# A change to a kernel

A Trainium2 kernel in Tile for eight cores. Each change is traced through the code before it is run; then its result is given, and at the end why.

## The inputs

From the reference program:

~~~python
kernel_name = 'mk_adj_resnorm_d4_adj_256_89f9fb'
~~~

The reference program's inputs, by name, type and shape, before any split over the cores:

~~~text
x: bfloat16 [16, 1024, 256]
adj: bfloat16 [16, 1024, 1024]
L0_gnn_W_q: bfloat16 [256, 256]
L0_gnn_W_k: bfloat16 [256, 256]
L0_gnn_W_v: bfloat16 [256, 256]
L0_gnn_W_e: bfloat16 [8, 1]
L0_gnn_W_o: bfloat16 [256, 256]
L1_gnn_gamma: bfloat16 [256]
L1_gnn_beta: bfloat16 [256]
L1_gnn_W_self: bfloat16 [256, 256]
L1_gnn_W_neigh: bfloat16 [256, 256]
L2_gnn_W_rel: bfloat16 [256, 256]
L2_gnn_b_rel: bfloat16 [256]
L2_gnn_W_root: bfloat16 [256, 256]
L2_gnn_ln_gamma: bfloat16 [256]
L2_gnn_ln_beta: bfloat16 [256]
L3_gnn_eps: bfloat16 [1]
L3_gnn_W1: bfloat16 [256, 512]
L3_gnn_b1: bfloat16 [512]
L3_gnn_W2: bfloat16 [512, 256]
L3_gnn_b2: bfloat16 [256]
~~~

## The kernel

This version passes the check below.

~~~python
from collections import deque
from contextlib import ExitStack
import concourse.bass as bass
from concourse import mybir
from concourse.masks import make_identity
BF = mybir.dt.bfloat16
F32 = mybir.dt.float32
I32 = mybir.dt.int32
ACT = mybir.ActivationFunctionType
ALU = mybir.AluOpType
PSUM = bass.MemoryType.PSUM
BIG = 1e30
EPS = 1e-5
NB, T, D, H, HD = 2, 8, 256, 8, 32
IB = 256
DVE_HEADS = ((), ())
def input_shard_spec():
    ax = ("core_a", "core_b", "hbm")
    return {"x": (ax, None, None), "adj": (ax, None, None)}
def kernel(tc, ins, outs):
    with ExitStack() as es:
        _body(tc, tc.nc, ins, outs, es)
def _body(tc, nc, ins, outs, es):
    nc.scalar.preload_act_table_set("natural_log_exp_and_others")
    const = es.enter_context(tc.tile_pool(name="const", bufs=1))
    sb = es.enter_context(tc.tile_pool(name="sb", bufs=2))
    small = es.enter_context(tc.tile_pool(name="small", bufs=4))
    ps_ = es.enter_context(tc.tile_pool(name="ps", bufs=1, space=PSUM))
    def bank(shape, dt, tag="mm"):
        return ps_.tile(shape, dt, name=tag, tag=tag, bufs={"sc": 5, "mm": 3}[tag])
    xnat = [const.tile([128, T, D], BF, name=f"x0_{b}") for b in range(NB)]
    nat = {}
    def load_x(b):
        nc.sync.dma_start(out=xnat[b][:], in_=ins["x"][b].rearrange("(p t) f -> p t f", t=T))
    def load_adj(b, c):
        nat[b, c] = sb.tile([128, 2, 1024], BF, name="nat", tag="nat", bufs=3)
        nc.sync.dma_start(out=nat[b, c][:], in_=ins["adj"][b].rearrange("(p t) j -> p t j", t=T)[:, 2 * c : 2 * c + 2, :])
    def load_w(name, kt, cols, eng, temp=False):
        w = sb.tile([128, kt, cols], BF, name="P", tag="P", bufs=8) if temp else const.tile([128, kt, cols], BF, name="w_" + name)
        eng.dma_start(out=w[:], in_=ins[name].rearrange("(k p) o -> p k o", p=128))
        return w
    load_x(0)
    we_b = const.tile([128, H], BF, name="we_b")
    nc.scalar.dma_start(out=we_b[:], in_=ins["L0_gnn_W_e"].rearrange("h o -> (o h)").partition_broadcast(128))
    wk, wq = (load_w("L0_gnn_W_" + c, 2, D, nc.scalar, True) for c in "kq")
    load_adj(0, 0)
    wv = load_w("L0_gnn_W_v", 2, D, nc.scalar, True)
    load_adj(0, 1)
    wo = load_w("L0_gnn_W_o", 2, D, nc.sync, True)
    load_adj(0, 2)
    warm = sb.tile([128, 512], BF, name="P", tag="P", bufs=8)
    nc.gpsimd.memset(warm[:], 0.0)
    ident = const.tile([128, 128], BF, name="ident")
    make_identity(nc, ident[:])
    pow2 = const.tile([128, H], F32, name="pow2")
    for h in range(H):
        nc.gpsimd.memset(pow2[:, h : h + 1], float(1 << h))
    eps_t = const.tile([128, 1], F32, name="eps_t")
    nc.gpsimd.memset(eps_t[:], EPS)
    vx = [const.tile([128, T, H, HD + 1], BF, name=f"vx{b}") for b in range(NB)]
    for b in range(NB):
        nc.gpsimd.memset(vx[b][:, :, :, HD : HD + 1], 1.0)
    wef = const.tile([128, H], F32, name="wef")
    neg = const.tile([128, H], F32, name="neg")
    sgn = const.tile([128, H], F32, name="sgn")
    mask = const.tile([128, 1], F32, name="mask")
    maski = const.tile([128, 1], I32, name="maski")
    diag = const.tile([128, H, 128], BF, name="diag")
    def edge_weights():
        nc.vector.tensor_copy(out=wef[:], in_=we_b[:])
        nc.vector.tensor_scalar(out=neg[:], in0=wef[:], scalar1=0.0, scalar2=None, op0=ALU.is_lt)
        nc.vector.tensor_scalar(out=sgn[:], in0=neg[:], scalar1=-2.0, scalar2=1.0, op0=ALU.mult, op1=ALU.add)
        nc.vector.tensor_tensor(out=neg[:], in0=neg[:], in1=pow2[:], op=ALU.mult)
        nc.vector.reduce_sum(out=mask[:], in_=neg[:], axis=mybir.AxisListType.X)
        nc.vector.tensor_copy(out=maski[:], in_=mask[:])
        nc.vector.tensor_tensor(out=wef[:], in0=wef[:], in1=sgn[:], op=ALU.mult)
        nc.vector.tensor_scalar(out=wef[:], in0=wef[:], scalar1=1e-20, scalar2=None, op0=ALU.max)
        nc.vector.tensor_tensor(out=wef[:], in0=wef[:], in1=sgn[:], op=ALU.mult)
        for h in range(H):
            nc.vector.tensor_scalar(out=diag[:, h, :], in0=ident[:], scalar1=wef[:, h : h + 1], scalar2=None, op0=ALU.mult)
    def signs(eng, heads):
        v = eng.value_load(maski[0:1, 0:1], min_val=0, max_val=255)
        return {h: eng.snap((v >> h) & 1, min_val=0, max_val=1) for h in heads}
    wT = {}
    def w_transpose(nm, w, eng, tag="sc"):
        ps = bank([128, 2, D], BF, tag)
        for kt in range(2):
            for ot in range(2):
                nc.tensor.transpose(ps[:, kt, ot * 128 : (ot + 1) * 128], w[:, ot, kt * 128 : (kt + 1) * 128], ident[:])
        wT[nm] = const.tile([128, 2, D], BF, name=f"wT{nm}")
        eng(out=wT[nm][:], in_=ps[:])
    adjT = [const.tile([128, T, 1024], BF, name=f"adjT{b}") for b in range(NB)]
    qT = [const.tile([128, 2, 1024], BF, name=f"qT{b}") for b in range(NB)]
    kT = [const.tile([128, 2, 1024], BF, name=f"kT{b}") for b in range(NB)]
    s_in = [const.tile([128, T], F32, name=f"s_in{b}") for b in range(NB)]
    s_out = [const.tile([128, T], F32, name=f"s_out{b}") for b in range(NB)]
    apn = {}
    for b in range(NB):
        nc.gpsimd.memset(s_out[b][:], 0.0)
    xT = [None] * NB
    def cp(e, out, in_):
        (nc.scalar.copy if e == "A" else nc.vector.tensor_copy)(out=out, in_=in_)
    def x_transpose(b, tag, e):
        xT[b] = sb.tile([128, 2, 1024], BF, name="xT", tag="xT", bufs=1)
        for f in range(2):
            ps = bank([128, 1024], BF, tag)
            for t in range(T):
                nc.tensor.transpose(ps[:, t * 128 : (t + 1) * 128], xnat[b][:, t, f * 128 : (f + 1) * 128], ident[:])
            cp(e[f], xT[b][:, f, :], ps[:])
    def proj(b, nm, hg, ih, tag, e):
        dst = (qT if nm == "q" else kT)[b]
        ps = bank([128, 512], F32, tag)
        sl = slice(ih * 512, (ih + 1) * 512)
        for k in range(2):
            nc.tensor.matmul(ps[:], wT[nm][:, k, hg * 128 : (hg + 1) * 128], xT[b][:, k, sl], start=(k == 0), stop=(k == 1))
        if nm == "k":
            cp(e, dst[:, hg, sl], ps[:])
        elif e == "A":
            nc.scalar.mul(out=dst[:, hg, sl], in_=ps[:], mul=HD**-0.5)
        else:
            nc.vector.tensor_scalar(out=dst[:, hg, sl], in0=ps[:], scalar1=HD**-0.5, scalar2=None, op0=ALU.mult)
    def vproj(b, j2, tag, e):
        ps = bank([128, 2, D], F32, tag)
        for u in range(2):
            for k in range(2):
                jt = j2 * 2 + u
                nc.tensor.matmul(ps[:, u, :], xT[b][:, k, jt * 128 : (jt + 1) * 128], wT["v"][:, k, :], start=(k == 0), stop=(k == 1))
        cp(e, vx[b][:, j2 * 2 : j2 * 2 + 2, :, 0:HD], ps[:].rearrange("p u (h d) -> p u h d", d=HD))
    def adj_T(b, c, u, tag, e):
        ps = bank([128, T, 128], BF, tag)
        for tj in range(T):
            nc.tensor.transpose(ps[:, tj, :], nat[b, c][:, u, bass.DynSlice(tj, 128, T)], ident[:])
        t = 2 * c + u
        cp(e, adjT[b][:, :, t * 128 : (t + 1) * 128], ps[:])
    def adj_mask(b, c, u, pool_an):
        if u == 0:
            apn[b, c] = sb.tile([128, 2, T, IB], BF, name="apn", tag="apn", bufs=2)
        src = adjT[b][:, :, (2 * c + u) * 128 : (2 * c + u + 1) * 128]
        us = slice(u * 128, (u + 1) * 128)
        m = sb.tile([128, T, 128], BF, name="msk", tag="msk", bufs=2)
        nc.vector.tensor_scalar(out=m[:], in0=src, scalar1=0.0, scalar2=-BIG, op0=ALU.is_equal, op1=ALU.mult)
        nc.vector.tensor_tensor(out=apn[b, c][:, 0, :, us], in0=src, in1=m[:], op=ALU.add)
        (nc.gpsimd if pool_an else nc.vector).tensor_tensor(out=apn[b, c][:, 1, :, us], in0=src, in1=m[:], op=ALU.subtract)
    def pool_sum(dst, src, n, length):
        t = sb.tile([128, 1024], F32, name="tree", tag="tree", bufs=1)
        v = t[:, 0 : n * length // 2].rearrange("p (n l) -> p n l", n=n)
        half = length // 2
        nc.gpsimd.tensor_tensor(out=v, in0=src[:, :, 0:half], in1=src[:, :, half:length], op=ALU.add)
        while half > 2:
            half //= 2
            nc.gpsimd.tensor_tensor(out=v[:, :, 0:half], in0=v[:, :, 0:half], in1=v[:, :, half : 2 * half], op=ALU.add)
        nc.gpsimd.tensor_tensor(out=dst, in0=v[:, :, 0], in1=v[:, :, 1], op=ALU.add)
    def degrees(b, c):
        pool_sum(s_in[b][:, 2 * c : 2 * c + 2], nat[b, c][:], 2, 1024)
        z = small.tile([128, T], F32, name="dg", tag="dg")
        pool_sum(z[:], adjT[b][:, :, c * 256 : (c + 1) * 256], T, 256)
        nc.gpsimd.tensor_tensor(out=s_out[b][:], in0=z[:], in1=s_out[b][:], op=ALU.add)
    def inv_sqrt(dst, sg, n):
        z = small.tile([128, n], F32, name="z", tag=f"z{n}")
        nc.vector.tensor_scalar(out=z[:], in0=dst, scalar1=0.0, scalar2=None, op0=ALU.is_equal)
        nc.vector.tensor_tensor(out=dst, in0=dst, in1=z[:], op=ALU.add)
        nc.vector.tensor_scalar(out=z[:], in0=z[:], scalar1=-sg, scalar2=sg, op0=ALU.mult, op1=ALU.add)
        yield
        nc.scalar.activation(out=dst, in_=dst, func=ACT.Ln)
        nc.scalar.activation(out=dst, in_=dst, func=ACT.Exp, scale=-0.5)
        yield
        nc.vector.tensor_tensor(out=dst, in0=dst, in1=z[:], op=ALU.mult)
    att = {}
    rs = [const.tile([128, 4, 2, 2, 4], F32, name=f"rs{b}") for b in range(NB)]
    def attention(b):
        pend = deque()
        def av(n):
            while len(pend) > n:
                ib, hg, jp, r, p, acc = pend.popleft()
                for u in range(2):
                    for it in range(2):
                        first = jp == 0 and u == 0 and r == 0 and it == 0
                        last = jp == 3 and u == 1 and r == 3 and it == 1
                        if first:
                            acc.append(bank([128, 2, 4, HD + 1], F32, "mm"))
                        nc.tensor.matmul(acc[0][:, it, r, :], p[:, u, it * 128 : (it + 1) * 128], vx[b][:, jp * 2 + u, hg * 4 + r, :],
                                         start=first, stop=last, skip_group_check=True)
                if jp == 3 and r == 3:
                    w = rs[b][:, ib, hg, :, :]
                    nc.vector.reciprocal(out=w, in_=acc[0][:, :, :, HD])
                    nc.vector.tensor_tensor(out=att[b, ib][:, :, hg * 128 : (hg + 1) * 128].rearrange("p t (h d) -> p t h d", d=HD),
                                            in0=acc[0][:, :, :, 0:HD], in1=w.unsqueeze(3).to_broadcast([128, 2, 4, HD]), op=ALU.mult)
        for ib in range(4):
            isl = slice(ib * IB, (ib + 1) * IB)
            att[b, ib] = sb.tile([128, 2, D], BF, name="att", tag="att", bufs=3)
            for hg in range(2):
                acc = []
                for jp in range(4):
                    j0 = jp * 2
                    lag = len(pend)
                    sc = [None] * 4
                    def bias(r, sel):
                        return apn[b, ib][:, bass.ds(sel[hg * 4 + r], 1), j0 : j0 + 2, :].rearrange("p o j i -> p (o j) i")
                    for r in range(4):
                        sc[r] = bank([128, 2, IB], F32, "sc")
                        if r not in DVE_HEADS[b]:
                            nc.tensor.matmul(sc[r][:], diag[:, hg * 4 + r, :], bias(r, sel_pe), start=True, stop=False, skip_group_check=True)
                        if r < 3:
                            lag -= 1
                            av(max(lag, 2))
                    for u in range(2):
                        for r in range(4):
                            nc.tensor.matmul(sc[r][:, u, :], kT[b][32 * r : 32 * r + 32, hg, (j0 + u) * 128 : (j0 + u + 1) * 128],
                                             qT[b][32 * r : 32 * r + 32, hg, isl], start=(u == 0 and r in DVE_HEADS[b]), stop=(u == 1),
                                             tile_position=(32 * r, 0), skip_group_check=True)
                    av(2)
                    for r in range(4):
                        h = hg * 4 + r
                        if r in DVE_HEADS[b]:
                            nc.vector.scalar_tensor_tensor(out=sc[r][:], in0=bias(r, sel_dve), scalar=wef[:, h : h + 1], in1=sc[r][:], op0=ALU.mult, op1=ALU.add)
                    for r in range(4):
                        p = sb.tile([128, 2, IB], BF, name="P", tag="P", bufs=8)
                        nc.scalar.activation(out=p[:], in_=sc[r][:], func=ACT.Exp)
                        pend.append((ib, hg, jp, r, p, acc))
                    yield
        av(0)
        yield
    def ln(y, xo, xh=None):
        n = 2 if xh is None else 4
        st = small.tile([128, 2, 6], F32, name="st", tag="st")
        mv = small.tile([128, 2, 2], F32, name="mv", tag="mv")
        ve = small.tile([128, 4], F32, name="ve", tag="ve")
        nmr = small.tile([128, 2], F32, name="nmr", tag="nmr")
        for u in range(2):
            nc.vector.bn_stats(out=st[:, u, :], in_=y[:, u, :])
            nc.vector.bn_aggr(out=mv[:, u, :], in_=st[:, u, :])
        nc.vector.tensor_scalar(out=ve[:, 0:2], in0=mv[:, :, 1], scalar1=EPS, scalar2=None, op0=ALU.add)
        if xh is not None:
            nc.vector.reciprocal(out=ve[:, 2:4], in_=ve[:, 0:2])
            nc.vector.tensor_tensor(out=ve[:, 2:4], in0=ve[:, 2:4], in1=mv[:, :, 1], op=ALU.mult)
            nc.vector.tensor_scalar(out=ve[:, 2:4], in0=ve[:, 2:4], scalar1=EPS, scalar2=None, op0=ALU.add)
        yield
        nc.scalar.activation(out=ve[:, 0:n], in_=ve[:, 0:n], func=ACT.Ln)
        nc.scalar.activation(out=ve[:, 0:n], in_=ve[:, 0:n], func=ACT.Exp, scale=-0.5)
        yield
        nc.vector.scalar_tensor_tensor(out=nmr[:], in0=mv[:, :, 0], scalar=-1.0, in1=ve[:, 0:2], op0=ALU.mult, op1=ALU.mult)
        for u in range(2):
            nc.vector.tensor_scalar(out=xo[:, u, :], in0=y[:, u, :], scalar1=ve[:, u : u + 1], scalar2=nmr[:, u : u + 1], op0=ALU.mult, op1=ALU.add)
        if xh is not None:
            for u in range(2):
                nc.vector.tensor_scalar(out=xh[:, u, :], in0=xo[:, u, :], scalar1=ve[:, 2 + u : 3 + u], scalar2=None, op0=ALU.mult)
    class Lazy(dict):
        def __init__(self, tag, shape, bufs):
            self.tag, self.shape, self.bufs = tag, shape, bufs
        def __missing__(self, b):
            self[b] = sb.tile(self.shape, BF, name=self.tag, tag=self.tag, bufs=self.bufs)
            return self[b]
    xs = Lazy("xs", [128, T, D], 2)
    hT = Lazy("hT", [128, 2, 1024], 2)
    us = [Lazy("us", [128, T, D], 3) for _ in range(2)]
    W = {}
    done = set()
    chains = []
    def start(ch):
        next(ch)
        chains.append(ch)
    def tsl(c):
        return slice(2 * c, 2 * c + 2)
    def new(tag, dt, bufs):
        return sb.tile([128, 2, D], dt, name=tag, tag=tag, bufs=bufs)
    def to_T(b, c, src, g, be, e):
        ps = bank([128, 2, 256], BF)
        for f in range(2):
            for u in range(2):
                nc.tensor.transpose(ps[:, f, u * 128 : (u + 1) * 128], src[:, u, f * 128 : (f + 1) * 128], ident[:])
        for f in range(2):
            dst = hT[b][:, f, c * 256 : (c + 1) * 256]
            if e == "A":
                nc.scalar.activation(out=dst, in_=ps[:, f, :], func=ACT.Identity, scale=g[:, f : f + 1], bias=be[:, f : f + 1])
            else:
                nc.vector.tensor_scalar(out=dst, in0=ps[:, f, :], scalar1=g[:, f : f + 1], scalar2=be[:, f : f + 1], op0=ALU.mult, op1=ALU.add)
    def weight_mm(ps, b, c, w, start=True, stop=True):
        for u in range(2):
            t = 2 * c + u
            for k in range(2):
                nc.tensor.matmul(ps[:, u, :], hT[b][:, k, t * 128 : (t + 1) * 128], w[:, k, :], start=start and k == 0, stop=stop and k == 1)
    def post(b, c):
        ps = bank([128, 2, 256], BF)
        for f in range(2):
            for u in range(2):
                nc.tensor.transpose(ps[:, f, u * 128 : (u + 1) * 128], att[b, c][:, u, f * 128 : (f + 1) * 128], ident[:])
        aT = sb.tile([128, 2, 256], BF, name="aT", tag="aT")
        nc.vector.tensor_copy(out=aT[:], in_=ps[:])
        isq = inv_sqrt(s_in[b][:, 2 * c : 2 * c + 2], 1.0, 2)
        next(isq)
        yield -0.3
        ps = bank([128, 2, D], F32)
        for u in range(2):
            for k in range(2):
                nc.tensor.matmul(ps[:, u, :], aT[:, k, u * 128 : (u + 1) * 128], wT["o"][:, k, :], start=(k == 0), stop=(k == 1))
        y, xh = new("y", F32, 3), new("xh", BF, 3)
        nc.vector.tensor_tensor(out=y[:], in0=ps[:], in1=xnat[b][:, tsl(c), :], op=ALU.add)
        next(isq)
        l = ln(y, xs[b][:, tsl(c), :], xh)
        next(l)
        yield -0.55
        yield -0.01
        next(l)
        next(isq, None)
        yield -0.05
        next(l, None)
        yield -0.05
        to_T(b, c, xh, W["g1"], W["be1"], "D")
        yield -0.3
        ps = bank([128, 2, D], F32)
        weight_mm(ps, b, c, W["wn"])
        for u in range(2):
            t = 2 * c + u
            nc.vector.tensor_scalar(out=us[0][b][:, t, :], in0=ps[:, u, :], scalar1=s_in[b][:, t : t + 1], scalar2=None, op0=ALU.mult)
        done.add(("post", b, c))
        yield -0.55
    def chain1(b, c, ps, w):
        for u in range(2):
            t = 2 * c + u
            nc.vector.scalar_tensor_tensor(out=w[:, u, :], in0=ps[:, u, :], scalar=s_out[b][:, t : t + 1], in1=w[:, u, :], op0=ALU.mult, op1=ALU.add)
        yield
        yield
        a = new("a", F32, 2)
        nc.scalar.activation(out=a[:], in_=w[:], func=ACT.Abs)
        nc.scalar.activation(out=a[:], in_=a[:], func=ACT.Exp, scale=-1.0)
        nc.scalar.activation(out=a[:], in_=a[:], func=ACT.Ln, bias=1.0)
        nc.vector.scalar_tensor_tensor(out=w[:], in0=w[:], scalar=0.0, in1=xs[b][:, tsl(c), :], op0=ALU.max, op1=ALU.add)
        yield
        y, xh = new("y", F32, 3), new("xh", BF, 3)
        nc.vector.tensor_tensor(out=y[:], in0=w[:], in1=a[:], op=ALU.add)
        l = ln(y, xs[b][:, tsl(c), :], xh)
        next(l)
        yield
        yield
        next(l)
        yield
        next(l, None)
        yield
        to_T(b, c, xh, W["g2"], W["be2"], "A")
        yield
        ps = bank([128, 2, D], F32)
        weight_mm(ps, b, c, W["wrel"])
        nc.scalar.copy(out=us[1][b][:, tsl(c), :], in_=ps[:])
        done.add(("l1", b, c))
    def chain2(b, c, ps):
        y, xx = new("y", F32, 3), new("xx", BF, 2)
        nc.vector.tensor_scalar(out=xx[:], in0=xs[b][:, tsl(c), :], scalar1=2.0, scalar2=None, op0=ALU.mult)
        nc.vector.scalar_tensor_tensor(out=y[:], in0=ps[:], scalar=0.0, in1=xx[:], op0=ALU.max, op1=ALU.add)
        l = ln(y, xs[b][:, tsl(c), :])
        next(l)
        yield
        yield
        next(l)
        yield
        next(l, None)
        done.add(("l2", b, c))
    def chain3(b, c, ps):
        y = new("y", F32, 3)
        nc.vector.tensor_tensor(out=y[:], in0=ps[:], in1=xs[b][:, tsl(c), :], op=ALU.add)
        l = ln(y, xs[b][:, tsl(c), :])
        next(l)
        yield
        yield
        next(l)
        yield
        next(l, None)
        done.add(("l3", b, c))
        if c % 2 == 1:
            gather(b, c // 2)
    def all_done(*key):
        return all(key + (c,) in done for c in range(4))
    def layers(b):
        while not all_done("post", b):
            yield 0
        isq = inv_sqrt(s_out[b][:], -1.0, T)
        next(isq)
        yield -0.05
        next(isq)
        yield -0.05
        next(isq, None)
        for c in range(4):
            w = new("w", F32, 4)
            ps = bank([128, 2, D], F32)
            weight_mm(ps, b, c, W["wsum"])
            nc.scalar.copy(out=w[:], in_=ps[:])
            yield 0.55
            ps = bank([128, 2, D], F32)
            for u in range(2):
                t = 2 * c + u
                for jt in range(T):
                    nc.tensor.matmul(ps[:, u, :], adjT[b][:, jt, t * 128 : (t + 1) * 128], us[0][b][:, jt, :], start=(jt == 0), stop=(jt == T - 1))
                if u == 1:
                    start(chain1(b, c, ps, w))
                yield 1.05
        while not all_done("l1", b):
            yield 0
        for c in range(4):
            ps = bank([128, 2, D], F32)
            for u in range(2):
                t = 2 * c + u
                nc.tensor.matmul(ps[:, u, :], one_row[:], W["brel"][:], start=True, stop=False)
                for k in range(2):
                    nc.tensor.matmul(ps[:, u, :], hT[b][:, k, t * 128 : (t + 1) * 128], W["wroot"][:, k, :], start=False, stop=False)
                for jt in range(T):
                    nc.tensor.matmul(ps[:, u, :], adjT[b][:, jt, t * 128 : (t + 1) * 128], us[1][b][:, jt, :], start=False, stop=(jt == T - 1))
                if u == 1:
                    start(chain2(b, c, ps))
                yield 1.45
        while not all_done("l2", b):
            yield 0
        x3 = xs[b]
        h3 = sb.tile([128, 2, 1024], BF, name="h3", tag="xT", bufs=1)
        hid = {}
        def agg(ih, f):
            ps = bank([128, 512], F32)
            for jt in range(T):
                nc.tensor.matmul(ps[:], x3[:, jt, f * 128 : (f + 1) * 128], adjT[b][:, jt, ih * 512 : (ih + 1) * 512], start=(jt == 0), stop=False)
                if jt == 3:
                    yield 1.05
            for u in range(4):
                nc.tensor.matmul(ps[:, u * 128 : (u + 1) * 128], x3[:, ih * 4 + u, f * 128 : (f + 1) * 128], W["eident"][:], start=False, stop=(u == 3))
            cp("AD"[f], h3[:, f, ih * 512 : (ih + 1) * 512], ps[:])
            yield 1.35
        def hidden(ih, m):
            if m == 0:
                hid[ih] = sb.tile([128, 4, 512], BF, name="hid", tag="hid", bufs=1)
            isl = slice(ih * 512, (ih + 1) * 512)
            ps = bank([128, 512], F32)
            for k in range(2):
                nc.tensor.matmul(ps[:], W["w1"][:, k, m * 128 : (m + 1) * 128], h3[:, k, isl], start=(k == 0), stop=(k == 1))
            if m % 2 == 0:
                nc.scalar.activation(out=hid[ih][:, m, :], in_=ps[:], func=ACT.Relu, bias=W["b1"][:, m : m + 1])
            else:
                nc.vector.tensor_scalar(out=hid[ih][:, m, :], in0=ps[:], scalar1=W["b1"][:, m : m + 1], scalar2=0.0, op0=ALU.add, op1=ALU.max)
        def final(c):
            ps = bank([128, 2, D], F32)
            for u in range(2):
                nc.tensor.matmul(ps[:, u, :], one_row[:], W["b2"][:], start=True, stop=False)
                for m in range(4):
                    nc.tensor.matmul(ps[:, u, :], hid[c // 2][:, m, ((2 * c + u) % 4) * 128 : ((2 * c + u) % 4 + 1) * 128], W["w2"][:, m, :], start=False, stop=(m == 3))
            start(chain3(b, c, ps))
        for args in ((0, 0), (0, 1), (1, 0)):
            yield from agg(*args)
        for m in range(4):
            hidden(0, m)
            yield 0.55
        yield from agg(1, 1)
        for c in range(2):
            final(c)
            yield 1.3
        for m in range(4):
            hidden(1, m)
            yield 0.55
        for c in range(2, 4):
            final(c)
            yield 1.3
    dst = outs[0].rearrange("(r b) (p t) f -> b p r (t f)", b=NB, t=T)
    def gather(b, hf):
        ev = sb.tile([128, 8, 4 * D], BF, name="ev", tag="ev", bufs=1)
        with tc.collective(replica_groups=[list(range(8))], shared_outs=[ev[:]], sems=1) as cc:
            (recv,) = cc.sems
            n = cc.remote_dma_broadcast_einops(ev[:], xs[b][:, hf * 4 : hf * 4 + 4, :].rearrange("p t f -> p (t f)"), remote_sem=recv, repeat="R p f -> S p R f")
            cc.wait_inc(recv, n, acquire=[ev[:]])
        for q in range(2):
            nc.sync.dma_start(out=dst[b][:, 4 * q : 4 * q + 4, hf * 4 * D : (hf + 1) * 4 * D], in_=ev[:, 4 * q : 4 * q + 4, :])
    one_row = const.tile([128, 128], BF, name="one_row")
    def load_rest():
        load_x(1)
        W["wn"], W["ws"] = load_w("L1_gnn_W_neigh", 2, D, nc.gpsimd), load_w("L1_gnn_W_self", 2, D, nc.gpsimd)
        def load_vec(name, kt):
            v = const.tile([128, kt], BF, name="v_" + name)
            nc.gpsimd.dma_start(out=v[:], in_=ins[name].rearrange("(k p) -> p k", p=128))
            vf = const.tile([128, kt], F32, name="vf_" + name)
            nc.gpsimd.tensor_copy(out=vf[:], in_=v[:])
            return vf
        W["g1"], W["be1"] = load_vec("L1_gnn_gamma", 2), load_vec("L1_gnn_beta", 2)
        W["wsum"] = const.tile([128, 2, D], BF, name="wsum")
        nc.gpsimd.tensor_tensor(out=W["wsum"][:], in0=W["ws"][:], in1=W["wn"][:], op=ALU.add)
        W["wrel"], W["wroot"] = load_w("L2_gnn_W_rel", 2, D, nc.gpsimd), load_w("L2_gnn_W_root", 2, D, nc.gpsimd)
        W["w1"], W["w2"] = load_w("L3_gnn_W1", 2, 512, nc.gpsimd), load_w("L3_gnn_W2", 4, D, nc.gpsimd)
        W["g2"], W["be2"] = load_vec("L2_gnn_ln_gamma", 2), load_vec("L2_gnn_ln_beta", 2)
        W["b1"] = load_vec("L3_gnn_b1", 4)
        for key, name in (("b2", "L3_gnn_b2"), ("brel", "L2_gnn_b_rel")):
            W[key] = const.tile([128, D], BF, name=key)
            nc.gpsimd.memset(W[key][:], 0.0)
            nc.gpsimd.dma_start(out=W[key][0:1, :], in_=ins[name][:].unsqueeze(0))
        nc.gpsimd.memset(one_row[:], 0.0)
        nc.gpsimd.memset(one_row[0:1, :], 1.0)
        epsb = const.tile([128, 1], BF, name="epsb")
        nc.gpsimd.dma_start(out=epsb[:], in_=ins["L3_gnn_eps"][:].partition_broadcast(128))
        eps1 = const.tile([128, 1], F32, name="eps1")
        nc.gpsimd.tensor_scalar(out=eps1[:], in0=epsb[:], scalar1=1.0, scalar2=None, op0=ALU.add)
        W["eident"] = const.tile([128, 128], BF, name="eident")
        nc.gpsimd.tensor_scalar(out=W["eident"][:], in0=ident[:], scalar1=eps1[:], scalar2=None, op0=ALU.mult)
    es.enter_context(tc.manual_schedule(engines={mybir.EngineType.PE, mybir.EngineType.Activation, mybir.EngineType.DVE, mybir.EngineType.Pool}))
    for _ in range(11):
        ps = bank([128, 512], F32, "mm")
        nc.tensor.matmul(ps[:], warm[:, 0:128], warm[:], start=True, stop=True)
    edge_weights()
    x_transpose(0, "sc", "DA")
    w_transpose("k", wk, nc.scalar.copy)
    w_transpose("q", wq, nc.vector.tensor_copy)
    proj(0, "k", 0, 0, "sc", "A")
    proj(0, "q", 0, 0, "sc", "D")
    for u in range(2):
        adj_T(0, 0, u, "sc", "A")
        adj_mask(0, 0, u, False)
    proj(0, "k", 0, 1, "sc", "A")
    w_transpose("v", wv, nc.scalar.copy)
    sel_pe = signs(nc.tensor, range(H))
    dve_h = set(DVE_HEADS[0]) | set(DVE_HEADS[1])
    sel_dve = signs(nc.vector, [h for h in range(H) if h % 4 in dve_h])
    vproj(0, 0, "mm", "A")
    vproj(0, 1, "mm", "A")
    proj(0, "q", 1, 0, "mm", "D")
    proj(0, "k", 1, 0, "mm", "A")
    vproj(0, 2, "mm", "A")
    vproj(0, 3, "mm", "D")
    proj(0, "k", 1, 1, "mm", "D")
    degrees(0, 0)
    load_rest()
    load_adj(0, 3)
    def after(step, gen):
        while state["step"] < step:
            yield 0
        yield from gen
    def unit(cost, fn, *a):
        fn(*a)
        yield cost
    def prep_chunk(b, c):
        for u in range(2):
            adj_T(b, c, u, "mm", "D")
            yield 0.55
            adj_mask(b, c, u, False)
            if u:
                degrees(b, c)
                n = 4 * b + c + 3
                if n < 8:
                    load_adj(n // 4, n % 4)
            yield 0.05
    def rest0():
        yield from unit(0.55, proj, 0, "q", 0, 1, "mm", "D")
        yield from unit(0.55, proj, 0, "q", 1, 1, "mm", "D")
        yield from unit(0.3, w_transpose, "o", wo, nc.vector.tensor_copy, "mm")
    def prep_x1():
        yield from unit(1.05, x_transpose, 1, "mm", "DD")
        for nm in "kq":
            for hg in range(2):
                for ih in range(2):
                    yield from unit(0.55, proj, 1, nm, hg, ih, "mm", "D")
        for j2 in range(4):
            yield from unit(0.55, vproj, 1, j2, "mm", "D")
    state = {"step": 0}
    tasks = [after(8 * (4 * b + c - 1), prep_chunk(b, c)) for b in range(NB) for c in range(4) if b + c] + [rest0()]
    tasks += [after(8 * (4 * b + c + 1) + 2, post(b, c)) for b in range(NB) for c in range(4)]
    tasks += [after(6, prep_x1()), layers(0), layers(1)]
    def tick(budget):
        for ch in list(chains):
            if next(ch, "end") == "end":
                chains.remove(ch)
        left = budget
        for t in list(tasks):
            while left > 0:
                c = next(t, None)
                if c is None:
                    tasks.remove(t)
                    break
                left -= abs(c)
                if c <= 0:
                    break
        return left
    credit = 0.0
    for b in range(NB):
        for g, _ in enumerate(attention(b)):
            state["step"] = 32 * b + min(g + 1, 32)
            credit = min(credit + (0.7, 1.3)[b], 1.6)
            credit = tick(credit)
    state["step"] = 100
    while tasks or chains:
        tick(1.0)
~~~

## The check

Each version is built for the chip and then run in the instruction-level simulator with its race detector on. The run must end, and the outputs must be finite and agree with the reference within bounds. A version can fail by a data race, a semaphore race, a deadlock, NaN or inf, wrong values, a read of memory that it has not written, or a refusal by the build. The simulator fills memory that was never written with NaN and refuses most reads of bytes that still belong to an earlier tile. Tile gives a tile its slot at its first write; tiles of one tag take their slots in the order in which the code first writes them, while other ready work may be reordered; a deadlock over slots is found when the kernel is built.

## Change 1, to the kernel above

~~~diff
--- before.py
+++ after.py
@@ -406,7 +406,7 @@
                 if u == 1:
                     start(chain2(b, c, ps))
                 yield 1.45
-        while not all_done("l2", b):
+        while not (all_done("l2", b) and (b == 0 or all_done("l3", 0))):
             yield 0
         x3 = xs[b]
         h3 = sb.tile([128, 2, 1024], BF, name="h3", tag="xT", bufs=1)
@@ -492,7 +492,9 @@
         nc.gpsimd.tensor_scalar(out=eps1[:], in0=epsb[:], scalar1=1.0, scalar2=None, op0=ALU.add)
         W["eident"] = const.tile([128, 128], BF, name="eident")
         nc.gpsimd.tensor_scalar(out=W["eident"][:], in0=ident[:], scalar1=eps1[:], scalar2=None, op0=ALU.mult)
-    es.enter_context(tc.manual_schedule(engines={mybir.EngineType.PE, mybir.EngineType.Activation, mybir.EngineType.DVE, mybir.EngineType.Pool}))
+    E = mybir.EngineType
+    order = ExitStack()
+    order.enter_context(tc.manual_schedule(engines={E.PE, E.Activation, E.DVE, E.Pool}))
     for _ in range(11):
         ps = bank([128, 512], F32, "mm")
         nc.tensor.matmul(ps[:], warm[:, 0:128], warm[:], start=True, stop=True)
@@ -553,7 +555,7 @@
     state = {"step": 0}
     tasks = [after(8 * (4 * b + c - 1), prep_chunk(b, c)) for b in range(NB) for c in range(4) if b + c] + [rest0()]
     tasks += [after(8 * (4 * b + c + 1) + 2, post(b, c)) for b in range(NB) for c in range(4)]
-    tasks += [after(6, prep_x1()), layers(0), layers(1)]
+    tasks += [after(6, prep_x1()), layers(0)]
     def tick(budget):
         for ch in list(chains):
             if next(ch, "end") == "end":
@@ -576,5 +578,8 @@
             credit = min(credit + (0.7, 1.3)[b], 1.6)
             credit = tick(credit)
     state["step"] = 100
-    while tasks or chains:
-        tick(1.0)
+    order.close()
+    with tc.manual_schedule(engines={E.PE}):
+        tasks.insert(0, layers(1))
+        while tasks or chains:
+            tick(0.5)
~~~

### Trace

1. The hunks in diff order:
   - Hunk 1: the guard before `x3 = xs[b]` now also holds `layers(1)` until `all_done("l3", 0)`. It touches `h3` (tag `xT`, bufs=1), `hid` (bufs=1) and `ev` (bufs=1).
   - Hunk 2: `manual_schedule` moves from `es` into its own stack `order`. `E` is an alias.
   - Hunk 3: `layers(1)` leaves the task list used during attention.
   - Hunk 4: after attention `order` closes. A PE-only manual schedule opens, `layers(1)` goes to the front of the list, and the budget falls from 1.0 to 0.5. Tags affected by the new interleaving include `mm`, `y`, `xh`, `w`, `a`, `xx`, `us`, `hT`, `xT`, `hid`, `ev` and the small tags. No shape or index changes.

2. Names and context. `E` and `order` collide with nothing printed. The pools stay in `es`, so closing `order` frees no tile. `sel_pe` is read only in `attention`, which is exhausted before `order.close()`. No operand changes engine or memory.

3. Can the Python loop spin for ever? `layers(1)` at the front yields 0 until `all_done("post", 1)`. In `tick`, `c <= 0` breaks to the next task with 0.5 left, so the posts and `layers(0)` run. `state["step"]` is 100, above every `after` bound. The new guard waits on `l3` of b=0, which needs only `layers(0)` and its chains. At the guard `layers(1)` costs 0, so `layers(0)` gets a piece each tick. Nothing in `layers(0)` waits on batch 1. The loop ends.

4. What can deadlock once ACT, DVE and Pool are free? Tiles of a tag are first written in code order, and PE keeps code order. The earliest unissued instruction has only earlier producers. It can stall for a slot only if more tiles of its tag are live in code order than the tag has slots. The test is therefore the live count of each tag in the new code order.

5. `xT`, one slot: `xT[0]`, `xT[1]`, `h3` of b=0, `h3` of b=1. With `layers(1)` in front, could `h3` of b=1 be written while `hidden(1, m)` of b=0 still reads the older one? `hidden` precedes `final(2)` and `final(3)`, and chain3 adds `("l3", 0, 3)` only after those. The `all_done("l3", 0)` line closes it. The same line puts the b=0 `hid` tiles, last read in `final(3)`, before those of b=1. `prep_x1` and `proj` read `xT[1]` before b=1 attention.

6. `us`, three slots for four tiles: `us[0][0]`, `us[0][1]`, `us[1][0]`, `us[1][1]`. The fourth is written at the end of `chain1(1, 0)`, so layer 1 of b=0 must have read `us[0][0]` by then. `post(0, 3)` starts at step 34 and needs about eight ticks, so `layers(0)` starts near step 44. Its 10.6 cost units at up to 1.3 per step, shared with posts and `prep_chunk`, end around step 55 to 58. `layers(1)` starts only after step 64 and all of `post(1, c)`. The release comes first, with margin.

7. `mm`, three banks. `layers(1)` can hold one between u=0 and u=1; a paused `layers(0)` can hold another (`agg` at `jt == 3`, or between its own u values). Posts, `to_T` and chain bodies allocate a bank and read it out before any yield. The peak is two held and one transient, which is three.

8. `y`, three slots. chain1 writes `y` on its third tick after starting and last reads it on the sixth. In the tail, layer 1 costs 0.55, 1.05, 1.05, each exhausting 0.5, so starts are three ticks apart. Chains advance in list order, so the older chain finishes its `y` before the next writes one: one live. chain2 and chain3 hold `y` from start to the third tick after. chain2 starts are two ticks apart: two live.

9. Do two layers together exceed three? While `layers(1)` waits for `l1`, `layers(0)` adds two chain2 tiles, or two from `final(0)` and `final(1)`; with the single chain1 tile that is three. While `layers(1)` waits for `l2`, say its last chain2 starts at tick S. Its predecessor, from S-2, ends in the chain pass of S+1, before `layers(0)` runs. One plus the chain3 pair is again three. The pairs for c=0,1 and c=2,3 are separated by four `hidden` ticks.

10. Posts against the same tag. `post(1, 3)` writes `y` on its second tail tick, while `layers(0)` may have two chain2 tiles: three. `post(1, 2)` starts at step 58 and reaches its last `y` read about five ticks later, near step 63, unless a negative credit skips a tick. An overlap reaching four would need it delayed several ticks. That margin is the narrowest found; the smaller tail budget slows starts without slowing chains, which helps.

11. Other tags. `xh` is first written at the end of `ln` and read the next tick or, in a post, on its next step. `a` lives one tick of two slots. `w` is live about five ticks at one per three ticks: two of four. `xx` is read in the step that writes it. `mv` and `ve` follow `y`, at most three of four. `hT` and `xs` have one tile per batch and two slots.

12. PSUM bits. Within a bank the u=0 group finishes before u=1 sets `start`, and `first_mm` clears bits without touching data, as the Trainium skill's PSUM page says. Within each of the two regions PE remains in manual order, so groups cannot interleave differently there. Bank conflicts of PE against freed ACT and DVE are ordered by the dependencies on the tile.

13. Collectives. With Pool free, can the gathers swap? `ev` has one slot and its writes keep code order. Hunk 1 places both b=0 gathers before any b=1 chain3, since `gather(0, 1)` is called in the same step that adds `("l3", 0, 3)`. `cc.wait_inc(recv, n, acquire=[ev[:]])` precedes the stores. All eight cores run the same program. How `tc.collective` signals readiness is not printed; the operands and waits themselves are unchanged.

14. Values. chain3 overwrites `xs[0]` while `agg` reads it as `x3`, but all four `agg` calls for that batch precede... this is wrong as stated: `final(0)` follows all four `agg` calls, so the corrected fact is that every `x3` read comes first. Arithmetic is unchanged by the reorder.

15. Weighing. No live count above its slots follows from the lines. The riskiest new access is the write of `h3` for b=1 into the single `xT` slot while `layers(1)` has priority; `all_done("l3", 0)` closes it. The residual risk is a slot deadlock on `y`, then an unseen collective rule under the freed Pool order. The forecast is a pass.

Verdict before the run: it passes the check (chance of passing: 73 in 100).

### Result

The version passed the check.

## Why change 1 passed

A near version deadlocked:

~~~text
concourse.bass_interp.DeadlockException: Deadlock detected!
Tile h3_4879 (needed by I-4893, InstTensorCopy from kernel.py::102) is waiting for a slot of tag 'xT' of pool 'sb' (bufs=1); all of that tag's slots are held by h3_4382.
Tile mm_4908 (needed by I-4909, InstMatmult from kernel.py::417) is waiting for a slot of tag 'mm' (without tag= or offset=, a tile's tag is its name) of pool 'ps' (bufs=3); all of that tag's slots are held by mm_4871, mm_4880, mm_4894.
If the tiles on a line above must be live at the same time, raise bufs= for their tag or give some of them another tag.
[cut]
~~~

From that version to this one:

~~~diff
--- before.py
+++ after.py
@@ -407,5 +407,5 @@
                     start(chain2(b, c, ps))
                 yield 1.45
-        while not all_done("l2", b):
+        while not (all_done("l2", b) and (b == 0 or all_done("l3", 0))):
             yield 0
         x3 = xs[b]
~~~

The easiest place to break is tag `xT` with `bufs=1`: `h3` of b=1 takes the slot of `h3` of b=0. PE keeps code order, so if `layers(1)` writes its `agg` matmuls before the last `hidden` of b=0, the reads that free the slot sit behind them.

The near version lacked `(b == 0 or all_done("l3", 0))`. Its message shows `h3_4879` waiting on `h3_4382`. The ids fit `agg`: after `mm_4880` come twelve matmuls (eight plus four), then the copy I-4893; after `mm_4894`, twelve more and a copy, then `mm_4908` and I-4909, the third `agg`. By that count `mm_4880` and `mm_4894` wait for copies into the unplaced `h3`. `mm_4871` holds the third; its owner is not settled by the printed lines. PE stops at I-4909. Only the `hidden` matmuls read `h3`, and PE has issued all that is written before I-4909, so a slot still held by `h3_4382` means that b=0 reads are written behind it. The code allows this: each `agg` piece of `layers(1)` costs at least 1.05 of a 0.5 budget, so `layers(0)`, later in the list, gets nothing meanwhile.

With the guard, `("l3", 0, 3)` is added only after `final(3)`, which follows every `hidden` of b=0, so all reads of the old `h3` precede the new write in code order. The rule is the message's slot wait plus code-order PE. The near version is a build-time deadlock; neither version was run on a chip.

The trace in hindsight. Step 5 decided it: it names the one-slot `xT`, the read in `hidden(1, m)` and the guard, which is the very line the near version lacked. The recount agrees: y is written on tick three and last read on tick six, layer 1 costs 4 × 2.65 = 10.6, and the `mm` peak is three. Step 14 corrects its own opening. Step 6 rests on estimated steps (44, 55 to 58), step 10 on an estimated margin, and step 13 on unprinted collective code. The pass settles, for the build and simulator, the doubts over `y` slots and the freed Pool order; it settles nothing about the chip.

To carry over. When a batch's layers are moved ahead of another's in code order while PE stays in that order, check each single-slot tag they share: no PE read of the old tile may be written behind PE work that waits for the first write of the new one, directly or through a bank held by the copy that makes that write.
